# A change to a kernel

A Trainium2 kernel in raw Bass for eight cores. Each change is traced through the code before it is run; then its result is given, and at the end why.

## The inputs

From the reference program:

~~~python
kernel_name = 'mk_prb_d1_jaxref_1024_d5003a'
def setup_inputs(seed: int = 0):
    np.random.seed(seed)
    _w = jnp.asarray
    def _L0_attn_setup():
        import jax, jax.numpy as jnp
        import numpy as np
        N_HEAD = 16
        GAMMA_MIN = 0.9
        GAMMA_MAX = 0.999
        GN_EPS = 1e-05
        def _gammas(n_head):
            lo = float(np.log(1.0 - GAMMA_MAX))
            hi = float(np.log(1.0 - GAMMA_MIN))
            return 1.0 - jnp.exp(jnp.linspace(lo, hi, n_head, dtype=jnp.float32))
        key = jax.random.key(seed)
        ks = jax.random.split(key, 5)
        B, T, C = (2, 2048, 1024)
        scale = 0.02
        return {'x': jax.random.normal(ks[0], (B, T, C), dtype=jnp.float32), 'wq': jax.random.normal(ks[1], (C, C), dtype=jnp.float32) * scale, 'wk': jax.random.normal(ks[2], (C, C), dtype=jnp.float32) * scale, 'wv': jax.random.normal(ks[3], (C, C), dtype=jnp.float32) * scale, 'wo': jax.random.normal(ks[4], (C, C), dtype=jnp.float32) * scale, 'gn_w': jnp.ones((C,), dtype=jnp.float32), 'gn_b': jnp.zeros((C,), dtype=jnp.float32)}
    _L0_attn_in = _L0_attn_setup()
    def _L0_ffn_setup():
        import jax, jax.numpy as jnp
        import numpy as np
        DIM = 1024
        HIDDEN = 3072
        SCALE = 1.0 / 127.0
        def _dequant(w_int, dtype):
            return w_int.astype(dtype) * jnp.asarray(SCALE, dtype)
        key = jax.random.key(seed)
        k_x, k_g, k_u, k_d = jax.random.split(key, 4)
        x = jax.random.normal(k_x, (4, 2048, DIM), dtype=jnp.float32)
        w_gate = jax.random.randint(k_g, (HIDDEN, DIM), -127, 128, dtype=jnp.int32)
        w_up = jax.random.randint(k_u, (HIDDEN, DIM), -127, 128, dtype=jnp.int32)
        w_down = jax.random.randint(k_d, (DIM, HIDDEN), -127, 128, dtype=jnp.int32)
        return {'x': x, 'w_gate': w_gate, 'w_up': w_up, 'w_down': w_down}
    _L0_ffn_in = _L0_ffn_setup()
    _d = {
        "L0_attn_x": _L0_attn_in["x"],
        "L0_attn_wq": _L0_attn_in["wq"],
        "L0_attn_wk": _L0_attn_in["wk"],
        "L0_attn_wv": _L0_attn_in["wv"],
        "L0_attn_wo": _L0_attn_in["wo"],
        "L0_attn_gn_w": _L0_attn_in["gn_w"],
        "L0_attn_gn_b": _L0_attn_in["gn_b"],
        "L0_ffn_w_gate": _L0_ffn_in["w_gate"],
        "L0_ffn_w_up": _L0_ffn_in["w_up"],
        "L0_ffn_w_down": _L0_ffn_in["w_down"],
    }
    _x0 = _d["L0_attn_x"]
    _d["L0_attn_x"] = jax.random.normal(jax.random.fold_in(jax.random.key(seed), 1), (32, 2048, 1024), dtype=_x0.dtype)
    del _x0
    return _d
~~~

## The kernel

This version passes the check below. Parts that the changes do not touch are left out, as marked.

~~~python
import numpy as np
import ml_dtypes
from contextlib import ExitStack
import concourse.bass as bass
import concourse.mybir as mybir
from concourse.bass_utils import run_bass_kernel_spmd
F32 = mybir.dt.float32
BF16 = mybir.dt.bfloat16
I32 = mybir.dt.int32
AF = mybir.ActivationFunctionType
ALU = mybir.AluOpType
B, T, C, H, D, FF = 32, 2048, 1024, 16, 64, 3072
NCORES = 8
BSEQ = B // NCORES
NC4 = 4
NU = 16
NP = 32
NF = BSEQ * NC4
NW = 12
R = 5
NJ = 16
L_FM = 12
NCL = 3
PAIRS = (0, 2, 4, 6, 8, 12, 14, 10)
K_ORDER = tuple(j + i for j in PAIRS for i in range(2))
SUM_ORDER = (0, 1, 2, 3, 4, 5, 6, 12, 7, 13, 8, 14, 9, 15, 10, 11)
COMBINED = ((0, 2, 4), (1, 3, 5), (6, 7))
N_AT = {q: n for n, q in enumerate((0, 2, 4, 1, 3, 5, 6, 7))}
LN_EPS = 1e-5
GN_EPS = 1e-5
INV127 = 1.0 / 127.0
CONSTS = (("ident", [128, 128], BF16), ("dq", [128, 1024], F32), ("dk", [128, 1024], F32),
          ("mask", [128, 128], F32), ("gm", [128, 1024], F32), ("g128", [128, 8], F32),
          ("bd64", [128, 128], F32), ("av32", [128, 128], F32), ("mhalf", [128, 16], F32),
          ("gnw", [128, 8], F32), ("gnb", [128, 8], F32))
def _gammas():
    lo = float(np.log(1.0 - 0.999))
    hi = float(np.log(1.0 - 0.9))
    lin = np.linspace(lo, hi, H, dtype=np.float32)
    return (1.0 - np.exp(lin.astype(np.float64)))
def make_consts():
    g = _gammas()
    i = np.arange(128, dtype=np.float64)
    dq = np.zeros((128, 8, 128), dtype=np.float32)
    dk = np.zeros((128, 8, 128), dtype=np.float32)
    gm = np.zeros((128, 8, 128), dtype=np.float32)
    g128 = np.zeros((128, 8), dtype=np.float32)
    bd = np.zeros((128, 128), dtype=np.float32)
    for half in range(2):
        rows = slice(64 * half, 64 * half + 64)
        bd[rows, rows] = 1.0 / 64.0
        for pr in range(8):
            h = 2 * pr + half
            dq[rows, pr] = (g[h] ** i).astype(np.float32)
            dk[rows, pr] = (g[h] ** (-i)).astype(np.float32)
            gm[rows, pr, rows] = np.float32(g[h] ** 128)
            g128[rows, pr] = np.float32(g[h] ** 128)
    mask = np.triu(np.ones((128, 128), dtype=np.float32))
    return dict(dq=dq.reshape(128, 1024), dk=dk.reshape(128, 1024), gm=gm.reshape(128, 1024),
                g128=g128, bd64=bd, mask=mask,
                av32=np.tile(np.eye(32, dtype=np.float32) / 8.0, (4, 4)),
                mhalf=np.full((128, 16), -0.5, dtype=np.float32),
                ident=np.eye(128, dtype=np.float32).astype(ml_dtypes.bfloat16))
# ... lines 64 to 84 left out
def d_pe0(f):
    return 15 * min(f, NCL) + 21 * max(0, f - NCL)
def d_ev0(f):
    return 8 * min(f, NCL) + 14 * max(0, f - NCL)
def build_nc():
    nc = bass.Bass("TRN2", target_bir_lowering=False)
    dram = {}
    dram["x"] = nc.dram_tensor("x", [BSEQ * NC4, 4, 128, C], F32, kind="ExternalInput").ap()
    dram["xq"] = nc.dram_tensor("xq", [BSEQ * NC4, 4, 128, C], F32, kind="ExternalInput").ap()
    dram["wa"] = nc.dram_tensor("wa", [12, 128, 2048], F32, kind="ExternalInput").ap()
    dram["wgu"] = nc.dram_tensor("wgu", [NW, 128, 4096], I32, kind="ExternalInput").ap()
    dram["wd"] = nc.dram_tensor("wd", [6, 128, 4096], I32, kind="ExternalInput").ap()
    dram["wo"] = nc.dram_tensor("wo", [2, 128, 4096], F32, kind="ExternalInput").ap()
    for nm, shp, dt in CONSTS:
        dram[nm] = nc.dram_tensor(nm, shp, dt, kind="ExternalInput").ap()
    dram["out"] = nc.dram_tensor("out", [BSEQ * NC4, 4, 128, C], F32, kind="ExternalOutput").ap()
    for nm, n in (("s_a", 6), ("s_gu", NW), ("s_d", 8), ("s_n", 14)):
        dram[nm] = nc.dram_tensor(nm, [n, 128, 4096], BF16, kind="Internal").ap()
    with ExitStack() as ctx:
        def S(name, shape, dt):
            return ctx.enter_context(nc.sbuf_tensor("sb_" + name, shape, dt))
        xn = S("xn", [128, 4 * 4096], BF16)
        yt = S("yt", [128, 4 * 4096], BF16)
        ha = S("ha", [128, 24 * 512], BF16)
# ... lines 109 to 111 left out
        xtm = [S(f"xtm{i}", [128, 1024], BF16) for i in range(2)]
        cst = {nm: S(nm, shp, dt) for nm, shp, dt in CONSTS}
        ul = S("ul", [128, 1024], F32)
        ut = [S(f"ut{i}", [128, 384], F32) for i in range(2)]
        rt = [S(f"rt{i}", [128, 384], BF16) for i in range(2)]
        rl = [S(f"rl{i}", [128, 1024], BF16) for i in range(2)]
        silu = [S(f"silu{i}", [128, 512], F32) for i in range(2)]
        st6 = S("st6", [128, 96], F32)
        lnw = S("lnw", [128, 32], F32)
        lnr = S("lnr", [128, 32], F32)
        lnq = S("lnq", [128, 16], F32)
        lnp = S("lnp", [128, 48], F32)
        gst = S("gst", [128, 192], F32)
        gmv = S("gmv", [128, 16], F32)
        gr = S("gr", [128, 16], F32)
        gs = S("gs", [128, 32], F32)
        ab = S("ab", [128, 24], F32)
        vt2 = S("vt2", [128, 1024], BF16)
        ident = cst["ident"]
        qh = [ha[:, 4096 + 512 * i:4096 + 512 * (i + 1)] for i in range(4)]
        kh = [ha[:, 6144 + 512 * i:6144 + 512 * (i + 1)] for i in range(2)]
        vt = [ha[:, 7168:8192], ha[:, 8192:9216], vt2[:]]
        ktm = [ha[:, 9216 + 512 * i:9216 + 512 * (i + 1)] for i in range(2)]
        at = [ha[:, 10240 + 1024 * i:10240 + 1024 * (i + 1)] for i in range(2)]
        pb = [ctx.enter_context(nc.psum_tensor(f"pb{i}", [128, 512], F32)) for i in range(8)]
        def sem(name):
            return ctx.enter_context(nc.semaphore(name))
        c_in = {nm: sem("c_" + nm) for nm, _, _ in CONSTS}
        c_rest = {nm: sem("c_rest_" + nm) for nm in ("dq", "dk", "gm")}
# ... lines 141 to 150 left out
        v_pe, q_pe, k_pe, t_pe, s_pe, kv_pe, y_pe, l_pe = (
            sem(n) for n in ("v_pe", "q_pe", "k_pe", "t_pe", "s_pe", "kv_pe", "y_pe", "l_pe"))
        g_pe, u_pe, d_pe, gm_pe = (sem(n) for n in ("g_pe", "u_pe", "d_pe", "gm_pe"))
        v_ev, t_ev, y_ev, g_ev, cast_a, na_ev = (
            sem(n) for n in ("v_ev", "t_ev", "y_ev", "g_ev", "cast_a", "na_ev"))
        q_ev, k_ev, s_ev, st_ev, bn_ev, h_ev, d_ev, ln_v, gn_v, z_ev, x_ev, s52_ev, s1_ev = (
            sem(n) for n in ("q_ev", "k_ev", "s_ev", "st_ev", "bn_ev", "h_ev", "d_ev", "ln_v", "gn_v", "z_ev",
                             "x_ev", "s52_ev", "s1_ev"))
        nv_ev = sem("nv_ev")
        r_ev, aff, ln_p, gn_p, yap, cast_p = (sem(n) for n in ("r_ev", "aff", "ln_p", "gn_p", "yap", "cast_p"))
# ... lines 161 to 173 left out
        def piece(j):
            b = piece_at[j]
            t = yt[:, 4096 * b:4096 * (b + 1)] if b < 4 else xn[:, 4096 * (b - 2):4096 * (b - 1)]
            return t.bitcast(F32)
        def piece_to(j):
            hf, part, kind = j // 6, j // 3 % 2, j % 3
            t = ring[kind][:] if hf == 0 else sums[:, 4096 * kind:4096 * (kind + 1)]
            return t.rearrange("p (k n) -> p k n", k=8)[:, :, 256 * part:256 * part + 256]
        def proj_w(kind, s, hf):
            i = ("v", "q", "k").index(kind)
            return ring[slot_of[(kind, s, 0)]][:] if hf == 0 else sums[:, 4096 * i:4096 * (i + 1)]
        def proj_in(kind, s, hf):
            return landed[(kind, s, 0)] if hf == 0 else (s_in[("v", "q", "k").index(kind)], 16 * s)
        def d_block(f, q, a, c):
            slot = ring[slot_of[("d", f, q)]]
            return slot[:].rearrange("p (j a c n) -> p j a c n", j=2, a=2, c=2)[:, :, a, c, :]
# ... lines 190 to 197 left out
        def wait_n_out(e, n):
            if n > 1:
                e.wait_ge(n_st[n % 2], 16 * (1 + n % 2) * (n // 2))
            else:
# ... lines 202 to 204 left out
                if n == 1:
                    e.wait_ge(r_ev, 2 * NP)
        def a_tile(f, m):
            if m < 24:
                return ha[:, 512 * m:512 * (m + 1)]
            o = 4096 * (f % NC4) + 512 * (m - 24)
            return yt[:, o:o + 512]
        def xn_at(c, kc):
            return xn[:, 4096 * c + 512 * kc:4096 * c + 512 * (kc + 1)]
        def quad(t, g):
            return t[:].rearrange("p (k g f) -> p k g f", k=8, g=4)[:, :, g, :]
        def a_ln_chunk(s, c):
            if s == 0:
                return c + 1 if c < 3 else None
            return 4 * s + 3 if c == 1 else None
        def f_ln_chunk(f):
            s, i = divmod(f, NC4)
            return 4 * (s + 1) + i - 1 if i > 0 and s + 1 < BSEQ else None
        def sync_program(e):
            def load_x(key, mt):
                kind, n = key
                i = xjob[key]
                if i > 0:
                    before, m = jobs[i - 1]
                    if before == "ln":
                        e.wait_ge(aff, 4 * m + mt + 1)
                    else:
                        e.wait_ge(out_st[mt], 16 * (m + 1))
                e.dma_start(out=xt[mt][:], in_=dram["xq" if kind == "ln" else "x"][n, mt]).then_inc(x_in[mt], 16)
            def const(nm):
                e.dma_start(out=cst[nm][:], in_=dram[nm]).then_inc(c_in[nm], 16)
            def const_first(nm):
                e.dma_start(out=cst[nm][:, 0:256], in_=dram[nm][:, 0:256]).then_inc(c_in[nm], 16)
            def const_rest(nm):
                e.dma_start(out=cst[nm][:, 256:1024], in_=dram[nm][:, 256:1024]).then_inc(c_rest[nm], 16)
            def raw(j):
                if j >= 6:
                    before = max(i for i in range(j) if piece_at[i] == piece_at[j])
                    e.wait_ge(*cast_of[before])
                e.dma_start(out=piece(j), in_=dram["wa"][j]).then_inc(raw_in[j], 16)
            def wait_released(key):
                kind, a, b = key
# ... lines 247 to 285 left out
            def sums_load(s, kind):
                e.wait_ge(d_pe, d_pe0(4 * s - 1) + (3, 12, 15)[kind])
                e.dma_start(out=sums[:, 4096 * kind:4096 * (kind + 1)],
                            in_=dram["s_a"][3 + kind]).then_inc(s_in[kind], 16)
            def store_a(i):
                hf, kind = divmod(i, 3)
                for part in range(2):
                    e.wait_ge(*cast_of[6 * hf + 3 * part + kind])
                e.dma_start(out=dram["s_a"][i], in_=proj_w(("v", "q", "k")[kind], 0, hf)).then_inc(a_st, 16)
# ... lines 295 to 302 left out
            raw(2)
            const_first("dk")
            const("mask")
            const("g128")
            const_first("gm")
            raw(3)
            load_x(("ln", 1), 0)
# ... lines 310 to 355 left out
        def gpsimd_program(e):
            def cast(j):
                e.wait_ge(raw_in[j], 16)
                e.tensor_copy(piece_to(j), piece(j).rearrange("p (k n) -> p k n", k=8)).then_inc(cast_p, 1)
            def stage(i):
                if i < NW:
                    dst, src, done = dram["s_gu"][i], dram["wgu"][i], staged_gu[i]
                else:
                    q = i - NW
                    src = dram["wo"][q - 5] if q in (5, 6) else dram["wd"][min(q, 5)]
                    dst, done = dram["s_d"][q], staged_d[q]
                e.dma_start(out=dst.rearrange("p (a n) -> a p n", a=4),
                            in_=src.rearrange("p (a n) -> a p n", a=4)).then_inc(done, 16)
            def ln_scale(n):
                e.wait_ge(ln_v, 23 * n + 23)
                e.tensor_tensor(lnp[:, 32:48], lnp[:, 16:32], cst["mhalf"][:], ALU.pow).then_inc(ln_p, 1)
                e.wait_ge(ln_p, n + 1)
            def ln_apply(n, mt):
                e.wait_ge(x_in[mt], 16 * (xjob[("ln", n)] + 1))
                if 4 * n + mt >= 2:
                    e.wait_ge(x_ev, 4 * n + mt - 1)
                for g in range(4):
                    i = 4 * mt + g
                    m = e.tensor_scalar(quad(xtm[mt % 2], g), quad(xt[mt], g), lnp[:, i:i + 1],
                                        lnp[:, 32 + i:33 + i], ALU.add, ALU.mult)
                m.then_inc(aff, 1)
            def state(s, p):
                c, pr = divmod(p, 8)
                pg = NP * s + p
                gmp = cst["gm"][:, 128 * pr:128 * (pr + 1)]
                if pg == 0:
                    e.wait_ge(c_in["gm"], 16)
                elif pg == 2:
                    e.wait_ge(c_rest["gm"], 16)
                e.wait_ge(st_ev, 4 * pg + 3)
                if pg >= 2:
                    e.wait_ge(y_pe, pg - 1)
                e.tensor_tensor(rt[p % 2][:].rearrange("p (s n) -> p s n", s=3),
                                ut[p % 2][:].rearrange("p (s n) -> p s n", s=3),
                                gmp.unsqueeze(1).to_broadcast([128, 3, 128]), ALU.mult).then_inc(r_ev, 1)
                e.wait_ge(st_ev, 4 * pg + 4)
                e.tensor_tensor(rl[c % 2][:, 128 * pr:128 * (pr + 1)], ul[:, 128 * pr:128 * (pr + 1)],
                                gmp, ALU.mult).then_inc(r_ev, 1)
            e.wait_ge(c_in["mhalf"], 16)
            ln_scale(0)
            for mt in range(4):
                ln_apply(0, mt)
            staged = 0
            for s in range(BSEQ):
# ... lines 405 to 425 left out
                        ln_apply(n, 3)
                state(s, NP - 2)
                state(s, NP - 1)
                while s == 0 and staged < NW + 8:
                    stage(staged)
                    staged += 1
                e.wait_ge(gn_v, 17 * s + 14)
                e.tensor_tensor(gs[:, 24:32], gs[:, 16:24], cst["mhalf"][:, 0:8], ALU.pow).then_inc(gn_p, 1)
                e.wait_ge(gn_v, 17 * s + 17)
                for c in range(NC4):
# ... lines 436 to 455 left out
        def scalar_program(e):
            def cast(j):
                e.wait_ge(raw_in[j], 16)
                e.activation(piece_to(j), piece(j).rearrange("p (k n) -> p k n", k=8),
                             AF.Copy).then_inc(cast_a, 1)
            def evac_v(s, u, i):
                ug = NU * s + u
                e.wait_ge(v_pe, 2 * ug + i + 1)
                e.activation(vt[ug % 3][:, 512 * i:512 * (i + 1)], pb[i][:], AF.Copy).then_inc(v_ev, 1)
            def evac_t(s, p):
                e.wait_ge(t_pe, NP * s + p + 1)
                e.activation(ktm[p % 2], pb[3][:], AF.Copy).then_inc(t_ev, 1)
            def evac_y(s, p):
                e.wait_ge(y_pe, NP * s + p + 1)
                e.activation(yt[:, 512 * p:512 * (p + 1)], pb[7][:], AF.Copy).then_inc(y_ev, 1)
            def negate(f, q):
                n = N_AT[q]
# ... lines 473 to 525 left out
        def vector_program(e):
# ... lines 527 to 531 left out
            def ln_sums(n):
# ... lines 533 to 541 left out
                e.wait_ge(ln_v, v0 + 19)
                e.tensor_add(lnr[:, 16:32].unsqueeze(2), w[:, :, 0:1], w[:, :, 1:2]).then_inc(ln_v, 1)
            def ln_params(n):
                v0 = 23 * n
                e.wait_ge(l_pe, n + 1)
                e.wait_ge(aff, 4 * n)
                e.tensor_scalar(lnp[:, 0:16], pb[3][:, 0:16], -1.0, 0.0, ALU.mult, ALU.add).then_inc(ln_v, 1)
                e.wait_ge(ln_v, v0 + 21)
                e.tensor_mul(lnq[:], lnp[:, 0:16], lnp[:, 0:16]).then_inc(ln_v, 1)
                e.wait_ge(ln_v, v0 + 22)
                e.scalar_tensor_tensor(lnp[:, 16:32], pb[3][:, 16:32], LN_EPS, lnq[:],
                                       ALU.add, ALU.subtract).then_inc(ln_v, 1)
            def turn(n, mt):
                c = n % NC4
                e.wait_ge(aff, 4 * n + mt + 1)
                if n in (2, 3) and mt == 0:
                    e.wait_ge(*cast_of[n + 2])
                    e.wait_ge(*cast_of[n + 7])
                e.transpose(xn[:, 4096 * c:4096 * (c + 1)].rearrange("p (k t) -> p k t", k=8)[
                    :, :, 128 * mt:128 * (mt + 1)], xtm[mt % 2][:].rearrange("p (k t) -> p k t", k=8)
                    ).then_inc(x_ev, 1)
            def evac_q(s, p):
                pr = p % 8
                if s == 0 and p in (0, 2):
                    e.wait_ge((c_in if p == 0 else c_rest)["dq"], 16)
                e.wait_ge(q_pe, NP * s + p + 1)
                e.tensor_mul(qh[p % 4].rearrange("p (s t) -> p s t", s=4),
                             pb[2 if p % 2 == 0 else 1][:].rearrange("p (s t) -> p s t", s=4),
                             cst["dq"][:, 128 * pr:128 * (pr + 1)].unsqueeze(1).to_broadcast([128, 4, 128])
                             ).then_inc(q_ev, 1)
            def evac_k(s, p):
                pr = p % 8
                if s == 0 and p in (0, 2):
                    e.wait_ge((c_in if p == 0 else c_rest)["dk"], 16)
                e.wait_ge(k_pe, NP * s + p + 1)
                e.tensor_mul(kh[p % 2].rearrange("p (s t) -> p s t", s=4),
                             pb[0 if p % 2 == 0 else 2][:].rearrange("p (s t) -> p s t", s=4),
                             cst["dk"][:, 128 * pr:128 * (pr + 1)].unsqueeze(1).to_broadcast([128, 4, 128])
                             ).then_inc(k_ev, 1)
            def evac_s(s, p):
                if s == 0 and p == 0:
                    e.wait_ge(c_in["mask"], 16)
                e.wait_ge(s_pe, NP * s + p + 1)
                for hh in range(2):
                    e.tensor_mul(at[p % 2][:, 512 * hh:512 * (hh + 1)].rearrange("p (s t) -> p s t", s=4),
                                 pb[5 + hh][:].rearrange("p (s t) -> p s t", s=4),
                                 cst["mask"][:].unsqueeze(1).to_broadcast([128, 4, 128])).then_inc(s_ev, 1)
            def state(s, p):
                pg = NP * s + p
                pr = p % 8
                if s == 0 and p == 0:
                    e.wait_ge(c_in["g128"], 16)
                if p < 8:
                    e.wait_ge(z_ev, 2 * s + 1)
                e.wait_ge(kv_pe, pg + 1)
                if pg >= 2:
                    e.wait_ge(r_ev, 2 * pg - 3)
                last = ul[:, 128 * pr:128 * (pr + 1)]
                for k in range(4):
                    if k > 0:
                        e.wait_ge(st_ev, 4 * pg + k)
                    src = last if k == 0 else ut[p % 2][:, 128 * (k - 1):128 * k]
                    dst = last if k == 3 else ut[p % 2][:, 128 * k:128 * (k + 1)]
                    e.scalar_tensor_tensor(dst, src, cst["g128"][:, pr:pr + 1], pb[4][:, 128 * k:128 * (k + 1)],
                                           ALU.mult, ALU.add).then_inc(st_ev, 1)
            def y_stats(s, p):
                c, pr = divmod(p, 8)
                o = 24 * pr + 6 * c
                e.wait_ge(y_ev, NP * s + p + 1)
                e.bn_stats(gst[:, o:o + 6], yt[:, 512 * p:512 * (p + 1)]).then_inc(bn_ev, 1)
# ... lines 612 to 679 left out
            for s in range(BSEQ):
                if s > 0:
                    e.wait_ge(r_ev, 2 * NP * s)
                    e.wait_ge(n_st[1], 32 * 4)
                e.memset(ul[:], 0.0).then_inc(z_ev, 1)
                e.memset(rl[1][:], 0.0).then_inc(z_ev, 1)
                for u in range(NU):
                    c, g = divmod(u, 4)
                    n = a_ln_chunk(s, c)
# ... lines 689 to 703 left out
                    evac_k(s, 2 * u)
                    if n is not None and g == (2 if n == 1 else 1):
                        ln_params(n)
                    evac_q(s, 2 * u + 1)
                    if u > 0:
                        state(s, 2 * u - 1)
                    evac_s(s, 2 * u)
                    if n == 1:
                        if g == 1:
                            ln_stats(n, 1)
# ... lines 714 to 737 left out
                for f in range(NC4 * s, NC4 * s + NC4):
                    n = f_ln_chunk(f)
                    i = f % NC4
                    for fm in range(24):
                        if i == 0 and fm == 1:
                            state(s, NP - 2)
                            evac_s(s, NP - 1)
                        if i == 0 and fm == 3:
                            state(s, NP - 1)
# ... lines 747 to 824 left out
        def tensor_program(e):
            def ln_mean(n):
                e.wait_ge(ln_v, 23 * n + 20)
                e.matmul(pb[3][:, 0:32], cst["av32"][:], lnr[:], start=True, stop=True).then_inc(l_pe, 1)
# ... lines 829 to 838 left out
            def proj_qk(kind, s, p, bank, done):
                c, pr = divmod(p, 8)
                w = proj_w(kind, s, pr // 4)
                for kc in range(8):
                    o = 512 * kc + 128 * (pr % 4)
                    m = e.matmul(pb[bank][:], w[:, o:o + 128], xn_at(c, kc), start=kc == 0, stop=kc == 7)
                m.then_inc(done, 1)
            def ret_t(s, p):
                e.wait_ge(k_ev, NP * s + p + 1)
                e.wait_ge(t_ev, NP * s + p)
                k = kh[p % 2]
                for b in range(4):
                    m = e.matmul(pb[3][:, 128 * b:128 * (b + 1)], k[:, 128 * b:128 * (b + 1)], ident[:],
                                 start=True, stop=True)
                m.then_inc(t_pe, 1)
            def ret_kv(s, p):
                pg = NP * s + p
                e.wait_ge(t_ev, pg + 1)
                e.wait_ge(st_ev, 4 * pg)
                v = vt[(pg // 2) % 3]
                for b in range(4):
                    m = e.matmul(pb[4][:, 128 * b:128 * (b + 1)], ktm[p % 2][:, 128 * b:128 * (b + 1)],
                                 v[:, 256 * b + 128 * (p % 2):256 * b + 128 * (p % 2) + 128],
                                 start=True, stop=True)
                m.then_inc(kv_pe, 1)
            def ret_cross(s, p):
                pg = NP * s + p
                c, pr = divmod(p, 8)
                e.wait_ge(y_ev, pg)
                e.wait_ge(z_ev, 2 * s + 2)
                e.wait_ge(r_ev, 2 * pg + 1)
                q = qh[p % 4]
                for b in range(4):
                    st = rl[(c + 1) % 2][:, 128 * pr:128 * (pr + 1)] if b == 0 else \
                        rt[p % 2][:, 128 * (b - 1):128 * b]
                    e.matmul(pb[7][:, 128 * b:128 * (b + 1)], st, q[:, 128 * b:128 * (b + 1)],
                             start=b == 0, stop=False, skip_group_check=True)
            def ret_inner(s, p):
                pg = NP * s + p
                e.wait_ge(s_ev, 2 * pg + 2)
                v = vt[(pg // 2) % 3]
                for b in range(4):
                    for hh in range(2):
                        o = 256 * b + 128 * (p % 2) + 64 * hh
                        m = e.matmul(pb[7][64 * hh:64 * hh + 64, 128 * b:128 * (b + 1)], v[:, o:o + 64],
                                     at[p % 2][:, 512 * hh + 128 * b:512 * hh + 128 * (b + 1)],
                                     start=False, stop=b == 3, skip_group_check=True)
                m.then_inc(y_pe, 1)
            def ret_s(s, p):
                pg = NP * s + p
                e.wait_ge(k_ev, pg + 1)
                e.wait_ge(q_ev, pg + 1)
                e.wait_ge(s_ev, 2 * pg)
                k = kh[p % 2]
                q = qh[p % 4]
                for b in range(4):
                    for hh in range(2):
                        part = slice(64 * hh, 64 * hh + 64)
                        m = e.matmul(pb[5 + hh][:, 128 * b:128 * (b + 1)], k[part, 128 * b:128 * (b + 1)],
                                     q[part, 128 * b:128 * (b + 1)], start=True, stop=True)
                m.then_inc(s_pe, 1)
            def retention(s, p):
                if 1 <= p <= NP:
                    ret_kv(s, p - 1)
                if p >= 2:
                    ret_cross(s, p - 2)
                if p < NP:
                    e.wait_ge(ln_v, 23 * l_done)
                    ret_t(s, p)
                if p >= 2:
                    ret_inner(s, p - 2)
                if p < NP:
                    ret_s(s, p)
            e.wait_ge(c_in["av32"], 16)
            ln_mean(0)
            l_done = 1
            e.wait_ge(c_in["ident"], 16)
            for s in range(BSEQ):
                for u in range(NU):
# ... lines 918 to 940 left out
                    proj_qk("q", s, 2 * u, 2, q_pe)
                    if n is not None and g == (2 if n == 1 else 1):
                        e.wait_ge(t_ev, 2 * ug)
                        ln_mean(n)
                        l_done += 1
                    e.wait_ge(v_ev, 2 * ug + 1)
                    if s == 0 and c == 0:
                        e.wait_ge(*cast_of[3 * g + 2])
                    elif c == 0 and g % 2 == 0:
                        e.wait_ge(*proj_in("k", s, g // 2))
                    proj_qk("k", s, 2 * u, 0, k_pe)
                    e.wait_ge(v_ev, 2 * ug + 2)
                    proj_qk("q", s, 2 * u + 1, 1, q_pe)
                    if u == 0 and s > 0:
                        e.wait_ge(d_ev, d_ev0(4 * s))
                    retention(s, 2 * u)
                    e.wait_ge(q_ev, 2 * ug + 1)
                    proj_qk("k", s, 2 * u + 1, 2, k_pe)
                for f in range(NC4 * s, NC4 * s + NC4):
                    i = f % NC4
                    for fm in range(24):
                        w, m2 = divmod(fm, 2)
                        for t, done in ((0, g_pe), (1, u_pe)):
# ... lines 964 to 988 left out
                            if i == 0:
                                if tile == 1:
                                    retention(s, NP - 1)
                                elif tile == 4:
                                    retention(s, NP)
                                elif tile == 7:
                                    retention(s, NP + 1)
                                elif tile == 14:
                                    e.wait_ge(t_ev, NP * (s + 1))
                                    e.wait_ge(c_in["bd64"], 16)
                                    e.wait_ge(gn_v, 17 * s + 11)
                                    e.matmul(pb[3][:, 0:16], cst["bd64"][:], gr[:], start=True,
                                             stop=True).then_inc(gm_pe, 1)
                    def plain(q):
                        e.wait_ge(*landed[("d", f, q)])
# ... lines 1004 to 1048 left out
                                         stop=step > 4 and 8 * half + pos == 15, skip_group_check=True)
                        return m
                    if i == 0:
                        e.wait_ge(st_ev, 4 * NP * (s + 1))
                        e.wait_ge(s_ev, 2 * NP * (s + 1))
                        e.wait_ge(y_ev, NP * (s + 1))
                    else:
                        e.wait_ge(d_ev, d_ev0(f))
                    if f < NCL:
                        e.wait_ge(ln_v, 23 * l_done)
                        if i == 0:
                            e.wait_ge(gn_v, 17 * s + 12)
# ... lines 1061 to 1086 left out
def _slabs(wT, cols):
    k, n = wT.shape
    a = wT.reshape(k // 128, 128, n // cols, cols).transpose(2, 1, 0, 3)
    return np.ascontiguousarray(a.reshape(n // cols, 128, (k // 128) * cols))
def _quads(wT):
    k, n = wT.shape
    a = wT.reshape(k // 512, 4, 128, n).transpose(0, 2, 1, 3)
    return np.ascontiguousarray(a.reshape(k // 512, 128, 4 * n))
# ... lines 1095 to 1119 left out
~~~

## The check

Each version is built for the chip and then run in the instruction-level simulator with its race detector on. The run must end, and the outputs must be finite and agree with the reference within bounds. A version can fail by a data race, a semaphore race, a deadlock, NaN or inf, wrong values, a read of memory that it has not written, or a refusal by the build. The simulator fills memory that was never written with NaN and refuses most reads of bytes that still belong to an earlier tile.

## Change 1, to the kernel above

~~~diff
--- before.py
+++ after.py
@@ -29,8 +29,8 @@
 LN_EPS = 1e-5
 GN_EPS = 1e-5
 INV127 = 1.0 / 127.0
-CONSTS = (("ident", [128, 128], BF16), ("dq", [128, 1024], F32), ("dk", [128, 1024], F32),
-          ("mask", [128, 128], F32), ("gm", [128, 1024], F32), ("g128", [128, 8], F32),
+CONSTS = (("ident", [128, 128], BF16), ("dq", [128, 2048], F32), ("dk", [128, 2048], F32),
+          ("mask", [128, 512], F32), ("gm", [128, 1024], F32), ("g256", [128, 8], F32),
           ("bd64", [128, 128], F32), ("av32", [128, 128], F32), ("mhalf", [128, 16], F32),
           ("gnw", [128, 8], F32), ("gnb", [128, 8], F32))
 def _gammas():
@@ -40,11 +40,11 @@
     return (1.0 - np.exp(lin.astype(np.float64)))
 def make_consts():
     g = _gammas()
-    i = np.arange(128, dtype=np.float64)
-    dq = np.zeros((128, 8, 128), dtype=np.float32)
-    dk = np.zeros((128, 8, 128), dtype=np.float32)
+    i = np.arange(256, dtype=np.float64)
+    dq = np.zeros((128, 8, 256), dtype=np.float32)
+    dk = np.zeros((128, 8, 256), dtype=np.float32)
     gm = np.zeros((128, 8, 128), dtype=np.float32)
-    g128 = np.zeros((128, 8), dtype=np.float32)
+    g256 = np.zeros((128, 8), dtype=np.float32)
     bd = np.zeros((128, 128), dtype=np.float32)
     for half in range(2):
         rows = slice(64 * half, 64 * half + 64)
@@ -53,11 +53,12 @@
             h = 2 * pr + half
             dq[rows, pr] = (g[h] ** i).astype(np.float32)
             dk[rows, pr] = (g[h] ** (-i)).astype(np.float32)
-            gm[rows, pr, rows] = np.float32(g[h] ** 128)
-            g128[rows, pr] = np.float32(g[h] ** 128)
-    mask = np.triu(np.ones((128, 128), dtype=np.float32))
-    return dict(dq=dq.reshape(128, 1024), dk=dk.reshape(128, 1024), gm=gm.reshape(128, 1024),
-                g128=g128, bd64=bd, mask=mask,
+            gm[rows, pr, rows] = np.float32(g[h] ** 256)
+            g256[rows, pr] = np.float32(g[h] ** 256)
+    tri = np.triu(np.ones((128, 128), dtype=np.float32))
+    mask = np.ascontiguousarray(np.concatenate([tri, np.ones_like(tri), tri, tri], axis=1))
+    return dict(dq=dq.reshape(128, 2048), dk=dk.reshape(128, 2048), gm=gm.reshape(128, 1024),
+                g256=g256, bd64=bd, mask=mask,
                 av32=np.tile(np.eye(32, dtype=np.float32) / 8.0, (4, 4)),
                 mhalf=np.full((128, 16), -0.5, dtype=np.float32),
                 ident=np.eye(128, dtype=np.float32).astype(ml_dtypes.bfloat16))
@@ -112,8 +113,8 @@
         xtm = [S(f"xtm{i}", [128, 1024], BF16) for i in range(2)]
         cst = {nm: S(nm, shp, dt) for nm, shp, dt in CONSTS}
         ul = S("ul", [128, 1024], F32)
-        ut = [S(f"ut{i}", [128, 384], F32) for i in range(2)]
-        rt = [S(f"rt{i}", [128, 384], BF16) for i in range(2)]
+        ut = [S(f"ut{i}", [128, 128], F32) for i in range(2)]
+        rt = [S(f"rt{i}", [128, 128], BF16) for i in range(2)]
         rl = [S(f"rl{i}", [128, 1024], BF16) for i in range(2)]
         silu = [S(f"silu{i}", [128, 512], F32) for i in range(2)]
         st6 = S("st6", [128, 96], F32)
@@ -126,14 +127,16 @@
         gr = S("gr", [128, 16], F32)
         gs = S("gs", [128, 32], F32)
         ab = S("ab", [128, 24], F32)
-        vt2 = S("vt2", [128, 1024], BF16)
         ident = cst["ident"]
         qh = [ha[:, 4096 + 512 * i:4096 + 512 * (i + 1)] for i in range(4)]
         kh = [ha[:, 6144 + 512 * i:6144 + 512 * (i + 1)] for i in range(2)]
-        vt = [ha[:, 7168:8192], ha[:, 8192:9216], vt2[:]]
+        vt = [ha[:, 7168:8192], ha[:, 8192:9216], ha[:, 2048:3072]]
         ktm = [ha[:, 9216 + 512 * i:9216 + 512 * (i + 1)] for i in range(2)]
         at = [ha[:, 10240 + 1024 * i:10240 + 1024 * (i + 1)] for i in range(2)]
+        ao = [ha[:, 3072 + 512 * i:3584 + 512 * i] for i in range(2)]
         pb = [ctx.enter_context(nc.psum_tensor(f"pb{i}", [128, 512], F32)) for i in range(8)]
+        t_out = pb[3][:].bitcast(BF16)[:, 0:512]
+        kv_out = [pb[3][:, 256 + 128 * k:384 + 128 * k] for k in range(2)]
         def sem(name):
             return ctx.enter_context(nc.semaphore(name))
         c_in = {nm: sem("c_" + nm) for nm, _, _ in CONSTS}
@@ -234,9 +237,11 @@
             def const(nm):
                 e.dma_start(out=cst[nm][:], in_=dram[nm]).then_inc(c_in[nm], 16)
             def const_first(nm):
-                e.dma_start(out=cst[nm][:, 0:256], in_=dram[nm][:, 0:256]).then_inc(c_in[nm], 16)
+                w = 256 if nm == "gm" else 512
+                e.dma_start(out=cst[nm][:, 0:w], in_=dram[nm][:, 0:w]).then_inc(c_in[nm], 16)
             def const_rest(nm):
-                e.dma_start(out=cst[nm][:, 256:1024], in_=dram[nm][:, 256:1024]).then_inc(c_rest[nm], 16)
+                w = 256 if nm == "gm" else 512
+                e.dma_start(out=cst[nm][:, w:], in_=dram[nm][:, w:]).then_inc(c_rest[nm], 16)
             def raw(j):
                 if j >= 6:
                     before = max(i for i in range(j) if piece_at[i] == piece_at[j])
@@ -303,7 +308,7 @@
             raw(2)
             const_first("dk")
             const("mask")
-            const("g128")
+            const("g256")
             const_first("gm")
             raw(3)
             load_x(("ln", 1), 0)
@@ -387,13 +392,11 @@
                     e.wait_ge(c_in["gm"], 16)
                 elif pg == 2:
                     e.wait_ge(c_rest["gm"], 16)
-                e.wait_ge(st_ev, 4 * pg + 3)
+                e.wait_ge(st_ev, 2 * pg + 1)
                 if pg >= 2:
                     e.wait_ge(y_pe, pg - 1)
-                e.tensor_tensor(rt[p % 2][:].rearrange("p (s n) -> p s n", s=3),
-                                ut[p % 2][:].rearrange("p (s n) -> p s n", s=3),
-                                gmp.unsqueeze(1).to_broadcast([128, 3, 128]), ALU.mult).then_inc(r_ev, 1)
-                e.wait_ge(st_ev, 4 * pg + 4)
+                e.tensor_tensor(rt[p % 2][:], ut[p % 2][:], gmp, ALU.mult).then_inc(r_ev, 1)
+                e.wait_ge(st_ev, 2 * pg + 2)
                 e.tensor_tensor(rl[c % 2][:, 128 * pr:128 * (pr + 1)], ul[:, 128 * pr:128 * (pr + 1)],
                                 gmp, ALU.mult).then_inc(r_ev, 1)
             e.wait_ge(c_in["mhalf"], 16)
@@ -464,7 +467,7 @@
                 e.activation(vt[ug % 3][:, 512 * i:512 * (i + 1)], pb[i][:], AF.Copy).then_inc(v_ev, 1)
             def evac_t(s, p):
                 e.wait_ge(t_pe, NP * s + p + 1)
-                e.activation(ktm[p % 2], pb[3][:], AF.Copy).then_inc(t_ev, 1)
+                e.activation(ktm[p % 2], t_out, AF.Copy).then_inc(t_ev, 1)
             def evac_y(s, p):
                 e.wait_ge(y_pe, NP * s + p + 1)
                 e.activation(yt[:, 512 * p:512 * (p + 1)], pb[7][:], AF.Copy).then_inc(y_ev, 1)
@@ -565,44 +568,45 @@
                 if s == 0 and p in (0, 2):
                     e.wait_ge((c_in if p == 0 else c_rest)["dq"], 16)
                 e.wait_ge(q_pe, NP * s + p + 1)
-                e.tensor_mul(qh[p % 4].rearrange("p (s t) -> p s t", s=4),
-                             pb[2 if p % 2 == 0 else 1][:].rearrange("p (s t) -> p s t", s=4),
-                             cst["dq"][:, 128 * pr:128 * (pr + 1)].unsqueeze(1).to_broadcast([128, 4, 128])
+                e.tensor_mul(qh[p % 4].rearrange("p (s t) -> p s t", s=2),
+                             pb[2 if p % 2 == 0 else 1][:].rearrange("p (s t) -> p s t", s=2),
+                             cst["dq"][:, 256 * pr:256 * (pr + 1)].unsqueeze(1).to_broadcast([128, 2, 256])
                              ).then_inc(q_ev, 1)
             def evac_k(s, p):
                 pr = p % 8
                 if s == 0 and p in (0, 2):
                     e.wait_ge((c_in if p == 0 else c_rest)["dk"], 16)
                 e.wait_ge(k_pe, NP * s + p + 1)
-                e.tensor_mul(kh[p % 2].rearrange("p (s t) -> p s t", s=4),
-                             pb[0 if p % 2 == 0 else 2][:].rearrange("p (s t) -> p s t", s=4),
-                             cst["dk"][:, 128 * pr:128 * (pr + 1)].unsqueeze(1).to_broadcast([128, 4, 128])
+                e.tensor_mul(kh[p % 2].rearrange("p (s t) -> p s t", s=2),
+                             pb[0 if p % 2 == 0 else 2][:].rearrange("p (s t) -> p s t", s=2),
+                             cst["dk"][:, 256 * pr:256 * (pr + 1)].unsqueeze(1).to_broadcast([128, 2, 256])
                              ).then_inc(k_ev, 1)
             def evac_s(s, p):
                 if s == 0 and p == 0:
                     e.wait_ge(c_in["mask"], 16)
                 e.wait_ge(s_pe, NP * s + p + 1)
                 for hh in range(2):
-                    e.tensor_mul(at[p % 2][:, 512 * hh:512 * (hh + 1)].rearrange("p (s t) -> p s t", s=4),
-                                 pb[5 + hh][:].rearrange("p (s t) -> p s t", s=4),
-                                 cst["mask"][:].unsqueeze(1).to_broadcast([128, 4, 128])).then_inc(s_ev, 1)
+                    e.tensor_mul(at[p % 2][:, 512 * hh:512 * (hh + 1)], pb[5 + hh][:],
+                                 cst["mask"][:]).then_inc(s_ev, 1)
+                e.tensor_mul(ao[p % 2].rearrange("p (s t) -> p s t", s=2),
+                             pb[4][:].rearrange("p (s t) -> p s t", s=2),
+                             cst["mask"][:, 0:256].unsqueeze(1).to_broadcast([128, 2, 256])).then_inc(s_ev, 1)
             def state(s, p):
                 pg = NP * s + p
                 pr = p % 8
                 if s == 0 and p == 0:
-                    e.wait_ge(c_in["g128"], 16)
+                    e.wait_ge(c_in["g256"], 16)
                 if p < 8:
                     e.wait_ge(z_ev, 2 * s + 1)
                 e.wait_ge(kv_pe, pg + 1)
                 if pg >= 2:
                     e.wait_ge(r_ev, 2 * pg - 3)
                 last = ul[:, 128 * pr:128 * (pr + 1)]
-                for k in range(4):
+                for k in range(2):
                     if k > 0:
-                        e.wait_ge(st_ev, 4 * pg + k)
-                    src = last if k == 0 else ut[p % 2][:, 128 * (k - 1):128 * k]
-                    dst = last if k == 3 else ut[p % 2][:, 128 * k:128 * (k + 1)]
-                    e.scalar_tensor_tensor(dst, src, cst["g128"][:, pr:pr + 1], pb[4][:, 128 * k:128 * (k + 1)],
+                        e.wait_ge(st_ev, 2 * pg + 1)
+                    src, dst = (last, ut[p % 2][:]) if k == 0 else (ut[p % 2][:], last)
+                    e.scalar_tensor_tensor(dst, src, cst["g256"][:, pr:pr + 1], kv_out[k],
                                            ALU.mult, ALU.add).then_inc(st_ev, 1)
             def y_stats(s, p):
                 c, pr = divmod(p, 8)
@@ -704,9 +708,9 @@
                     evac_k(s, 2 * u)
                     if n is not None and g == (2 if n == 1 else 1):
                         ln_params(n)
-                    evac_q(s, 2 * u + 1)
                     if u > 0:
                         state(s, 2 * u - 1)
+                    evac_q(s, 2 * u + 1)
                     evac_s(s, 2 * u)
                     if n == 1:
                         if g == 1:
@@ -739,8 +743,9 @@
                     n = f_ln_chunk(f)
                     i = f % NC4
                     for fm in range(24):
+                        if i == 0 and fm == 0:
+                            state(s, NP - 2)
                         if i == 0 and fm == 1:
-                            state(s, NP - 2)
                             evac_s(s, NP - 1)
                         if i == 0 and fm == 3:
                             state(s, NP - 1)
@@ -844,22 +849,24 @@
                     m = e.matmul(pb[bank][:], w[:, o:o + 128], xn_at(c, kc), start=kc == 0, stop=kc == 7)
                 m.then_inc(done, 1)
             def ret_t(s, p):
-                e.wait_ge(k_ev, NP * s + p + 1)
-                e.wait_ge(t_ev, NP * s + p)
+                pg = NP * s + p
+                e.wait_ge(k_ev, pg + 1)
+                e.wait_ge(t_ev, pg)
+                e.wait_ge(st_ev, 2 * pg)
                 k = kh[p % 2]
                 for b in range(4):
-                    m = e.matmul(pb[3][:, 128 * b:128 * (b + 1)], k[:, 128 * b:128 * (b + 1)], ident[:],
-                                 start=True, stop=True)
+                    m = e.transpose(t_out[:, 128 * b:128 * (b + 1)], k[:, 128 * b:128 * (b + 1)], ident[:])
                 m.then_inc(t_pe, 1)
             def ret_kv(s, p):
                 pg = NP * s + p
+                e.wait_ge(ln_v, 23 * l_done)
                 e.wait_ge(t_ev, pg + 1)
-                e.wait_ge(st_ev, 4 * pg)
+                e.wait_ge(st_ev, 2 * pg)
                 v = vt[(pg // 2) % 3]
                 for b in range(4):
-                    m = e.matmul(pb[4][:, 128 * b:128 * (b + 1)], ktm[p % 2][:, 128 * b:128 * (b + 1)],
+                    m = e.matmul(kv_out[b // 2], ktm[p % 2][:, 128 * b:128 * (b + 1)],
                                  v[:, 256 * b + 128 * (p % 2):256 * b + 128 * (p % 2) + 128],
-                                 start=True, stop=True)
+                                 start=b % 2 == 0, stop=b % 2 == 1, skip_group_check=True)
                 m.then_inc(kv_pe, 1)
             def ret_cross(s, p):
                 pg = NP * s + p
@@ -868,47 +875,54 @@
                 e.wait_ge(z_ev, 2 * s + 2)
                 e.wait_ge(r_ev, 2 * pg + 1)
                 q = qh[p % 4]
-                for b in range(4):
-                    st = rl[(c + 1) % 2][:, 128 * pr:128 * (pr + 1)] if b == 0 else \
-                        rt[p % 2][:, 128 * (b - 1):128 * b]
-                    e.matmul(pb[7][:, 128 * b:128 * (b + 1)], st, q[:, 128 * b:128 * (b + 1)],
+                for b in range(2):
+                    st = rl[(c + 1) % 2][:, 128 * pr:128 * (pr + 1)] if b == 0 else rt[p % 2][:]
+                    e.matmul(pb[7][:, 256 * b:256 * (b + 1)], st, q[:, 256 * b:256 * (b + 1)],
                              start=b == 0, stop=False, skip_group_check=True)
             def ret_inner(s, p):
                 pg = NP * s + p
-                e.wait_ge(s_ev, 2 * pg + 2)
+                e.wait_ge(s_ev, 3 * pg + 3)
                 v = vt[(pg // 2) % 3]
                 for b in range(4):
                     for hh in range(2):
                         o = 256 * b + 128 * (p % 2) + 64 * hh
-                        m = e.matmul(pb[7][64 * hh:64 * hh + 64, 128 * b:128 * (b + 1)], v[:, o:o + 64],
-                                     at[p % 2][:, 512 * hh + 128 * b:512 * hh + 128 * (b + 1)],
+                        if b == 2:
+                            w, a = 256, ao[p % 2][:, 256 * hh:256 * (hh + 1)]
+                        elif b == 0:
+                            w, a = 256, at[p % 2][:, 512 * hh:512 * hh + 256]
+                        else:
+                            w, a = 128, at[p % 2][:, 512 * hh + 192 + 64 * b:512 * hh + 320 + 64 * b]
+                        m = e.matmul(pb[7][64 * hh:64 * hh + 64, 128 * b:128 * b + w], v[:, o:o + 64], a,
                                      start=False, stop=b == 3, skip_group_check=True)
                 m.then_inc(y_pe, 1)
-            def ret_s(s, p):
+            def score(p, hh, b):
+                part = slice(64 * hh, 64 * hh + 64)
+                w = 256 if b % 2 == 0 else 128
+                bank = pb[4] if b == 2 else pb[5 + hh]
+                o = 256 * hh if b == 2 else (0, 256, 0, 384)[b]
+                return e.matmul(bank[:, o:o + w], kh[p % 2][part, 128 * b:128 * (b + 1)],
+                                qh[p % 4][part, 128 * b:128 * b + w], start=True, stop=True)
+            def ret_s_first(s, p):
                 pg = NP * s + p
                 e.wait_ge(k_ev, pg + 1)
                 e.wait_ge(q_ev, pg + 1)
-                e.wait_ge(s_ev, 2 * pg)
-                k = kh[p % 2]
-                q = qh[p % 4]
-                for b in range(4):
-                    for hh in range(2):
-                        part = slice(64 * hh, 64 * hh + 64)
-                        m = e.matmul(pb[5 + hh][:, 128 * b:128 * (b + 1)], k[part, 128 * b:128 * (b + 1)],
-                                     q[part, 128 * b:128 * (b + 1)], start=True, stop=True)
+                e.wait_ge(s_ev, 3 * pg)
+                for hh, b in ((0, 0), (1, 0), (0, 1), (1, 2)):
+                    score(p, hh, b)
+            def ret_s_second(s, p):
+                for hh, b in ((1, 1), (0, 3), (1, 3), (0, 2)):
+                    m = score(p, hh, b)
                 m.then_inc(s_pe, 1)
             def retention(s, p):
-                if 1 <= p <= NP:
-                    ret_kv(s, p - 1)
                 if p >= 2:
                     ret_cross(s, p - 2)
                 if p < NP:
-                    e.wait_ge(ln_v, 23 * l_done)
+                    ret_s_first(s, p)
                     ret_t(s, p)
                 if p >= 2:
                     ret_inner(s, p - 2)
                 if p < NP:
-                    ret_s(s, p)
+                    ret_s_second(s, p)
             e.wait_ge(c_in["av32"], 16)
             ln_mean(0)
             l_done = 1
@@ -941,6 +955,7 @@
                     proj_qk("q", s, 2 * u, 2, q_pe)
                     if n is not None and g == (2 if n == 1 else 1):
                         e.wait_ge(t_ev, 2 * ug)
+                        e.wait_ge(st_ev, 2 * (2 * ug - 1))
                         ln_mean(n)
                         l_done += 1
                     e.wait_ge(v_ev, 2 * ug + 1)
@@ -949,6 +964,8 @@
                     elif c == 0 and g % 2 == 0:
                         e.wait_ge(*proj_in("k", s, g // 2))
                     proj_qk("k", s, 2 * u, 0, k_pe)
+                    if u > 0:
+                        ret_kv(s, 2 * u - 1)
                     e.wait_ge(v_ev, 2 * ug + 2)
                     proj_qk("q", s, 2 * u + 1, 1, q_pe)
                     if u == 0 and s > 0:
@@ -956,6 +973,7 @@
                     retention(s, 2 * u)
                     e.wait_ge(q_ev, 2 * ug + 1)
                     proj_qk("k", s, 2 * u + 1, 2, k_pe)
+                    ret_kv(s, 2 * u)
                 for f in range(NC4 * s, NC4 * s + NC4):
                     i = f % NC4
                     for fm in range(24):
@@ -989,12 +1007,15 @@
                             if i == 0:
                                 if tile == 1:
                                     retention(s, NP - 1)
+                                elif tile == 3:
+                                    ret_kv(s, NP - 1)
                                 elif tile == 4:
                                     retention(s, NP)
                                 elif tile == 7:
                                     retention(s, NP + 1)
                                 elif tile == 14:
                                     e.wait_ge(t_ev, NP * (s + 1))
+                                    e.wait_ge(st_ev, 2 * NP * (s + 1))
                                     e.wait_ge(c_in["bd64"], 16)
                                     e.wait_ge(gn_v, 17 * s + 11)
                                     e.matmul(pb[3][:, 0:16], cst["bd64"][:], gr[:], start=True,
@@ -1049,8 +1070,8 @@
                                          stop=step > 4 and 8 * half + pos == 15, skip_group_check=True)
                         return m
                     if i == 0:
-                        e.wait_ge(st_ev, 4 * NP * (s + 1))
-                        e.wait_ge(s_ev, 2 * NP * (s + 1))
+                        e.wait_ge(st_ev, 2 * NP * (s + 1))
+                        e.wait_ge(s_ev, 3 * NP * (s + 1))
                         e.wait_ge(y_ev, NP * (s + 1))
                     else:
                         e.wait_ge(d_ev, d_ev0(f))
~~~

### Trace

1. Hunks in the diff's order.
 - `CONSTS` and `make_consts`: `dq`, `dk` become [128, 2048] F32, `mask` [128, 512], `g128` becomes `g256`; decay powers run to 255 and `gm` holds g^256.
 - Allocations: `ut`, `rt` shrink to 128 columns; `vt2` goes, `vt[2]` is `ha[:, 2048:3072]`; `ao` is `ha[:, 3072:4096]`; `t_out` is the low 1 KiB of `pb[3]` as BF16, `kv_out` its columns 256:512.
 - Sync: first parts of `dq`/`dk` are 512 wide; `g256` is loaded.
 - GpSimd `state`: one [128, 128] `rt` product; waits `2 * pg + 1`, `2 * pg + 2`.
 - Scalar `evac_t`: reads `t_out`.
 - Vector: evacuations by 256 tokens; `evac_s` makes three increments and reads `pb[4]`; `state` has two steps; `evac_q` and `state(s, NP - 2)` move.
 - Tensor: `ret_t` transposes, `ret_kv` accumulates pairs and moves, scores split in two parts, new waits on `st_ev`, `s_ev`.

2. Space, growth first. `dq` +4096 B, `dk` +4096, `mask` +1536 give +9728 B per partition. `ut` gives back 2 × 1024 = 2048, `rt` 2 × 512 = 1024, `vt2` 2048, in all 5120. The net is +4608 B, which calls for a full sum.

3. Space, printed allocations after the change. `xn` 32768, `yt` 32768, `ha` 24576: 90112. `xtm` 4096. Constants: 256 + 8192 + 8192 + 2048 + 4096 + 32 + 512 + 512 + 64 + 32 + 32 = 23968. `ul` 4096, `ut` 1024, `rt` 512, `rl` 4096, `silu` 4096: 13824. Small ones: 384 + 128 + 128 + 64 + 192 + 768 + 64 + 64 + 128 + 96 = 2016. Subtotal: 134016 B.

4. Lines 109 to 111, where `ring`, `sums` and `xt` must be allocated, are left out, but use sizes them. `sums[:, 4096 * kind:...]` for three kinds is loaded from BF16 `s_a` by a sync-queue DMA, which cannot cast: 24576 B. `xt[mt]`, mt 0 to 3, takes F32 rows of 1024 the same way: 16384 B. A ring slot has 4096 BF16 columns, 8192 B, and `R = 5` reads as the slot count: 40960 B. The total is 134016 + 24576 + 16384 + 40960 = 215936 B.

5. The Trainium skill's SBUF page gives 224 KiB active per partition less a 16 KiB descriptor reserve, about 208 KiB, or 212992 B. The old kernel is 215936 − 4608 = 211328 B and fits with 1664 B left. The new one exceeds the limit by 2944 B. The finding depends on five ring slots (four would give 207744 B) and on the reserve being taken. The remaining places follow.

6. Does `vt[2]` or `ao` meet an FFN activation tile? `ha[:, 2048:4096]` is `a_tile` m = 4 to 7. For s = 2 the last pair pg = 95 uses vt[47 % 3] = vt[2], read by `ret_inner` at tile 7. If a tile is one gate or up product, m = 4 needs tiles 8 and 9, issued behind that read; matmuls complete in program order. The code computing `tile` is left out, so this closes only under that reading.

7. Bank 3. `ret_t` waits `t_ev` ≥ pg and `st_ev` ≥ 2 * pg, so both the copy and the state reads of pair pg − 1 are over. `ret_kv` waits `t_ev` ≥ pg + 1. At u = 2, `ln_mean(1)` waits `t_ev` ≥ 4 and `st_ev` ≥ 6, covering the kv of pair 2; kv of pair 3 is issued later and waits `ln_v` ≥ 23 * 2. These three readers of the bank are separated.

8. Accumulation bits. In `ret_kv`, b = 0 starts, b = 1 adds in columns 256:384; b = 2 starts in 384:512, clearing bits but not data of a finished sum, and b = 3 adds. `ret_cross` b = 0 clears bank 7, b = 1 overwrites clear bits, and `ret_inner` adds everywhere. Sums are right.

9. Do two row tiles meet in `pb[4]`? The score (1, 2) uses rows 64 to 127 and (0, 2) rows 0 to 63. Between them stand the four full-row transposes of `ret_t` and the opening scores of `ret_s_second`; the transposes read all 128 partitions, so they need both row halves and follow in program order. Neighbours (0, 3), (1, 3), (0, 2) go to banks 5, 6, 4.

10. Score indices. Key block 0 covers queries 0:256, with mask [tri, ones]; block 1 is at 256:384 and block 3 at 384:512, both tri. `ret_inner` computes 192 + 64 = 256 for b = 1 and 192 + 192 = 384 for b = 3. Block 2 uses `ao` at 256 * hh with mask 0:256. Outputs start at 128 * b. The scale 0.9^-255 is about 5e11, finite in F32 and BF16.

11. State counts. Each pair increments `st_ev` twice and `r_ev` twice. At pg = 2, `r_ev` ≥ 1 frees `ut[0]`; at pg = 33 it is 63 = 2 * 31 + 1, the `rt` product of pair 31. `evac_s` gives 3 per pair; `ret_inner` waits 3 * pg + 3, and the final wait is 96 at s = 0.

12. Deadlock at the tail: `retention(s, 31)` at tile 1 needs `st_ev` ≥ 62 for s = 0. `state(s, 30)` now runs at fm 0, fed by `ret_kv(s, 30)` at u = 15. In the loop, `state(s, 2 * u - 1)` needs `ret_kv` issued before `retention(s, 2 * u)`. The even `state` call sits in left-out lines, so its place is not decided here.

13. Operands and constants. The transpose has BF16 input, identity and output, in aligned even runs, legal in PSUM. ScalarE may read BF16 there. Pairs 0 and 1 read `dq`/`dk` columns 0:512, loaded first; pair 2 waits for `c_rest`.

14. Weighing: the printed synchronisation and arithmetic hold. The space sum fails at allocation, before anything runs, on every schedule. It uses one inferred count, `R = 5`, which places the old kernel just under the limit. The forecast is that the build refuses the kernel for lack of SBUF; otherwise the riskiest new access is `vt[2]` in `ha`, closed by the order at tile 7.

Verdict before the run: the build refuses it (chance of passing: 33 in 100).

### Result

The version was refused by the build.

~~~text
AssertionError: ran out of SBUF while allocating tensor sb_silu1 (dt.float32[128, 512]); need 2048B, have 960B (base=228384, top=229344)
  line 1129, in kernel: nc = build_nc()
  line 119, in build_nc: silu = [S(f"silu{i}", [128, 512], F32) for i in range(2)]
  line 106, in S: return ctx.enter_context(nc.sbuf_tensor("sb_" + name, shape, dt))
~~~

## Trying a fix

Steps 2 to 5 found this fault: growth of 9728 B against 5120 B given back. The message gives 960 B for 2048 B of `silu1`; with the printed 2016 B after it, 3104 B are missing. Storing `dq` as BF16 frees 4096 B and keeps the 256-token blocks.

~~~diff
--- before.py
+++ after.py
@@ -30,5 +30,5 @@
 GN_EPS = 1e-5
 INV127 = 1.0 / 127.0
-CONSTS = (("ident", [128, 128], BF16), ("dq", [128, 2048], F32), ("dk", [128, 2048], F32),
+CONSTS = (("ident", [128, 128], BF16), ("dq", [128, 2048], BF16), ("dk", [128, 2048], F32),
           ("mask", [128, 512], F32), ("gm", [128, 1024], F32), ("g256", [128, 8], F32),
           ("bd64", [128, 128], F32), ("av32", [128, 128], F32), ("mhalf", [128, 16], F32),
@@ -58,5 +58,6 @@
     tri = np.triu(np.ones((128, 128), dtype=np.float32))
     mask = np.ascontiguousarray(np.concatenate([tri, np.ones_like(tri), tri, tri], axis=1))
-    return dict(dq=dq.reshape(128, 2048), dk=dk.reshape(128, 2048), gm=gm.reshape(128, 1024),
+    return dict(dq=dq.reshape(128, 2048).astype(ml_dtypes.bfloat16), dk=dk.reshape(128, 2048),
+                gm=gm.reshape(128, 1024),
                 g256=g256, bd64=bd, mask=mask,
                 av32=np.tile(np.eye(32, dtype=np.float32) / 8.0, (4, 4)),
~~~

The shortage of 3104 B becomes a surplus of 992 B. The DMA keeps one dtype on both sides, and the host array matches it. `evac_q` multiplies F32 PSUM by a BF16 operand, which VectorE converts on load. The new risk is rounding of each query factor by at most about 0.4 percent, beside the BF16 rounding `qh` already has. Bank 4 row tiles and left-out `state` calls remain the main hidden risks. Chance of passing: 77 in 100.

The patched version failed with a data race.

~~~text
PsumBankConflict: PSUM bank conflict (core 0): PE WRITE(pb4) and the earlier PE WRITE(pb4) both use PSUM bank 4, partitions 0-31, and nothing orders them: the earlier instruction is PE instruction #61 and engine PE is only synchronized with PE instructions through #49. PSUM collision: two Tensor Engine matmuls from different row tiles (stationary operands at SBUF partitions 64 and 0, tiling mode 64x128) write the same PSUM bank quadrant (partitions 0-127 and 0-127) without ordering. The PE array runs different row tiles of one tiling mode concurrently; on trn2 this is NRT error 1004 (PSUM_COLLISION) at 4 or more fp32 columns per matmul and silently wrong sums at 1-2 columns. Order the two with a semaphore wait, or put them on different banks. (neuron-cc's scheduler fences such pairs, in a pass concourse does not run; Tile serializes the accesses to each PSUM bank.)
[cut]
~~~

### A second try, on top of the first

The first fault is gone: the allocation fits, and a race it hid now shows. The message names two unordered PE writes to `pb4`, with stationary operands at partitions 64 and 0. In `ret_s_first` the last score is (1, 2), on rows 64 to 127; in `ret_s_second` the last is (0, 2), on rows 0 to 63. The change's line `bank = pb[4] if b == 2 else pb[5 + hh]` joins both row tiles in one bank. Step 9 took the transposes between them as a fence, but the detector takes queue order as none across row tiles of one tiling mode, and PE is synchronized only through #49, before #61. Banks 5 and 6 each take one row half. A repair that keeps both in `pb[4]` and in this order needs completion of (1, 2) before (0, 2). A dedicated semaphore supplies it without depending on the ScalarE order, part of which is left out.

~~~diff
--- before.py
+++ after.py
@@ -162,4 +162,5 @@
                              "x_ev", "s52_ev", "s1_ev"))
         nv_ev = sem("nv_ev")
+        row_pe = sem("row_pe")
         r_ev, aff, ln_p, gn_p, yap, cast_p = (sem(n) for n in ("r_ev", "aff", "ln_p", "gn_p", "yap", "cast_p"))
         loads = ring_loads()
@@ -910,7 +911,10 @@
                 e.wait_ge(s_ev, 3 * pg)
                 for hh, b in ((0, 0), (1, 0), (0, 1), (1, 2)):
-                    score(p, hh, b)
+                    m = score(p, hh, b)
+                m.then_inc(row_pe, 1)
             def ret_s_second(s, p):
                 for hh, b in ((1, 1), (0, 3), (1, 3), (0, 2)):
+                    if b == 2:
+                        e.wait_ge(row_pe, NP * s + p + 1)
                     m = score(p, hh, b)
                 m.then_inc(s_pe, 1)
~~~

Each pair increments `row_pe` once at (1, 2), and pair pg waits for pg + 1 before (0, 2), so the two writes are ordered and the wait needs only an earlier PE instruction. The next pair's (1, 2) already follows `s_ev`, behind the previous `s_pe`. No SBUF is added, but one semaphore is. What remains is a further fault behind this one, in left-out `state` calls or in the numeric bounds with BF16 `dq`. Chance of passing: 77 in 100.

The patched version passed the check.

The run confirms that both faults are gone for the check: SBUF fits, and the `row_pe` wait orders the two writes to `pb4`. The patch cures both. It gives up F32 precision in `dq` and lets PE run (0, 2) only after (1, 2) completes. The outputs stayed within bounds with BF16 `dq`, though no run tested that rounding alone, and the patched version was not run on a chip.

## Why change 1 failed

The first rule comes from the builder: the allocations must end at or below its top. Before the change the kernel ended at 227840 B, and the 1504 B left protected it; the net growth of 4608 B used up that slack.

The second rule comes from the race detector, and the Trainium skill's PSUM page states it too: two TensorE writes from different row tiles of one tiling mode into one bank and quadrant need synchronisation, and queue order is not enough. To the detector, full-row transposes issued between them are no wait either. Before the change `ret_s` wrote only `pb[5 + hh]`, so each score bank saw one row half, and in the retention code `pb[4]` was written only by `ret_kv`, whose matmuls use all the rows.

On a chip. The build refuses this version, so no program exists and nothing reaches a chip.

The trace in hindsight. The forecast was right, and for the right cause. Steps 2 to 5 decided it; the growth of 4608 B and the printed subtotal of 134016 B recount correctly.

Step 5 is false in "fits with 1664 B left" and "exceeds the limit by 2944 B": the true figures are 1504 B and 3104 B. Its limit of 212992 B is also not the builder's top, 229344. The total of 215936 B in step 4 lies 16512 B below the real end, 232448; what fills that gap is not printed. The old kernel's 211328 B in step 5 is short by the same amount. The limit already leaves out the 16 KiB reserve and the sum adds only the tensors, so the sum came within 160 B of the true excess.

Step 9 raised the right question about `pb[4]` and answered it falsely for the check: the detector does not take the transposes and program order as ordering the two row tiles. So "the printed synchronisation and arithmetic hold" in step 14 is false too. The space refusal hid this second fault until the first try.

Step 4 rested on left-out allocations and took `R = 5` as the slot count. Step 6 rested on the left-out computation of `tile`, and step 12 left the even `state` call open. The patched version keeps both places as the change had them and passed, so the check found no fault there.

To carry over. When a change widens constants and drops scratch buffers in a kernel whose SBUF is nearly full, add up growth and savings in bytes per partition and set the net against the slack left, small buffers included. When it also moves matmuls of both row halves, in one tiling mode, into the same quadrants of one PSUM bank, look for a semaphore wait or an explicit drain between them, and do not count other matmuls in the queue as one.
